# A change to a kernel

A Trainium2 kernel in Tile. Each change is traced through the code before it is run; then its result is given, and at the end why.

## The inputs

From the reference program:

~~~python
kernel_name = 'mk_macaron_d1_jaxref_r4_2dcbd9'
~~~

The reference program's inputs, by name, type and shape:

~~~text
L0_attn_x: float32 [8, 512, 512]
L0_attn_Wq: float32 [512, 1024]
L0_attn_Wk: float32 [512, 256]
L0_attn_Wv: float32 [512, 128]
L0_attn_Wo: float32 [512, 512]
L0_attn_lq1: float32 [16, 32]
L0_attn_lq2: float32 [16, 32]
L0_attn_lk1: float32 [16, 32]
L0_attn_lk2: float32 [16, 32]
L0_attn_rms_w: float32 [32]
L0_ffn_router_w: float32 [512, 16]
L0_ffn_router_b: float32 [16]
L0_ffn_expert_w: float32 [512, 512]
L0_ffn_expert_b: float32 [512]
~~~

## The kernel

This version passes the check below.

~~~python
from contextlib import ExitStack
from types import SimpleNamespace
import concourse.bass as bass
import concourse.tile as tile
from concourse import mybir
from concourse._compat import with_exitstack
from concourse.masks import make_identity
F32 = mybir.dt.float32
I32 = mybir.dt.int32
AF = mybir.ActivationFunctionType
ALU = mybir.AluOpType
AX = mybir.AxisListType
PSUM = bass.MemoryType.PSUM
P = 128
B, S, E = 8, 512, 512
NT = B * S // P
TPB = S // P
EC = E // P
H, KVH, D = 16, 4, 32
R = H // KVH
NEXP = 16
TOPK = B * S // NEXP
LAM_INIT = 0.8 - 0.6 * 1.0
LN_EPS = 1e-5
RMS_EPS = 1e-8
BIG = 1e30
C_COSQ, C_SINQ, C_COSK, C_SINK = 0, S, 2 * S, 3 * S
C_SWAP = 4 * S
C_BLK = C_SWAP + P
C_LOW = C_BLK + P
C_SEG = C_LOW + P
C_ALL = C_SEG + B
@with_exitstack
def macaron_kernel(
    ctx: ExitStack,
    tc: tile.TileContext,
    x: bass.AP,
    wq: bass.AP,
    wk: bass.AP,
    wv: bass.AP,
    wo: bass.AP,
    lq1: bass.AP,
    lq2: bass.AP,
    lk1: bass.AP,
    lk2: bass.AP,
    rms_w: bass.AP,
    router_w: bass.AP,
    router_b: bass.AP,
    expert_w: bass.AP,
    expert_b: bass.AP,
    consts: bass.AP,
    out: bass.AP,
):
    nc = tc.nc
    xt = x.rearrange("b (i p) e -> b p i e", p=P)
    outt = out.rearrange("b (i p) e -> b p i e", p=P)
    keep = ctx.enter_context(tc.tile_pool(name="keep", bufs=1))
    x_sb = [keep.tile([P, TPB, E], F32, name=f"x{b}", tag=f"x{b}") for b in range(B)]
    rb_sb = keep.tile([P, NEXP], F32, name="rb_sb")
    nc.gpsimd.dma_start(rb_sb, router_b.partition_broadcast(P))
    cst = keep.tile([P, 2 * S], F32, name="cst")
    cosk, sink = cst[:, :S], cst[:, S:]
    ident = keep.tile([P, P], F32, name="ident")
    make_identity(nc, ident)
    mpos = keep.tile([P, S], F32, name="mpos")
    nc.gpsimd.memset(mpos, 0.0)
    nc.gpsimd.affine_select(
        out=mpos, in_=mpos, compare_op=ALU.is_ge, fill=BIG, base=S - P, pattern=[[-1, S]],
        channel_multiplier=1,
    )
    hsum = keep.tile([P, 4], F32, name="hsum")
    nc.gpsimd.memset(hsum, 1.0 / D)
    for base, mult in ((0, 1), (D - 1, -1)):
        nc.gpsimd.affine_select(
            out=hsum, in_=hsum, compare_op=ALU.is_ge, fill=0.0, base=base,
            pattern=[[-D * mult, 4]], channel_multiplier=mult,
        )
    ln_eps = keep.tile([P, 1], F32, name="ln_eps")
    nc.gpsimd.memset(ln_eps, LN_EPS)
    sum4 = keep.tile([P, NEXP], F32, name="sum4")
    def pool(name, side):
        stack = ExitStack()
        p = stack.enter_context(tc.tile_pool(name=name, bufs=1, side=side, reuse_waits="tile"))
        return SimpleNamespace(tile=p.tile, close=stack.close)
    banks = ctx.enter_context(tc.tile_pool(name="ps", bufs=1, space=PSUM))
    turns = {}
    def bank(of, name, shape=(P, S)):
        n = turns[of] = turns.get(of, -1) + 1
        return banks.tile(list(shape), F32, name=name, tag=f"b{of[n % len(of)]}")
    MISC = (6, 7)
    PRE_UPDATES = {4: 2, 5: 1, 6: 1, 7: 1, 8: 1, 9: 1, 10: 1, 11: 2, 12: 2, 13: 3, 14: 3, 15: 3, 16: 3, 17: 4}
    PRE_PRODUCTS = {0: 4, 5: 3}
    EARLY = [
        ((0, 0, 1, 1), 1, (2, 2, 3, 3), (3, 3, 4, 4), 5, 6, (5, 6, 7, 8)),
        ((2, 2, 3, 3), 4, (5, 5, 6, 6), (6, 7, 7, 8), 9, 10, (9, 10, 11, 11)),
    ]
    DRAIN = (0, 0, 1, 1, 1, 1, 2, 2, 2, 2, 1, 1, 1)
    ctx.enter_context(tc.manual_schedule())
    tiny = ctx.enter_context(tc.tile_pool(name="tiny", bufs=2))
    wpool = pool("weights", "left")
    wq_sb = wpool.tile([P, EC, 2 * H * D], F32, name="wq_sb")
    wk_sb = wpool.tile([P, EC, 2 * KVH * D], F32, name="wk_sb")
    wv_sb = wpool.tile([P, EC, KVH * D], F32, name="wv_sb")
    wo_sb = keep.tile([P, 2, 2, E], F32, name="wo_sb")
    rms_sb = keep.tile([P, 1], F32, name="rms_sb")
    over = keep.tile([P, 2, 4, R], F32, name="over")
    nc.gpsimd.memset(over, -1.0)
    neglam = over.rearrange("p g (q a) r -> p (g q) a r", a=2)[:, :, 1, :]
    def load_weights():
        nc.sync.dma_start(cst, consts[:, C_COSK:C_SWAP])
        nc.sync.dma_start(wk_sb, wk.rearrange("(c p) n -> p c n", p=P))
        nc.sync.dma_start(wv_sb, wv.rearrange("(c p) n -> p c n", p=P))
        nc.sync.dma_start(wq_sb, wq.rearrange("(c p) n -> p c n", p=P))
        for g in range(KVH):
            nc.sync.dma_start(
                rms_sb[g * D : (g + 1) * D, :], rms_w.rearrange("(d o) -> d o", o=1)
            )
        wo_v = wo.rearrange("(rh rl gp par d) n -> par rh d gp rl n", rh=2, rl=2, gp=2, par=2)
        for par in range(2):
            for rh in range(2):
                p0 = (2 * par + rh) * D
                for gp in range(2):
                    nc.sync.dma_start(wo_sb[p0 : p0 + D, gp], wo_v[par, rh, :, gp])
    lsum = [keep.tile([P, H], F32, name=f"lsum{n}", tag=f"lsum{n}") for n in range(2)]
    lqk = {}
    def lambda_load(n, a, c):
        def do(pool):
            lqk[n] = [pool.tile([P, H, D], F32, name=f"l{m}t{n}", tag=f"l{m}t") for m in "qk"]
            nc.sync.dma_start(lqk[n][0], a.partition_broadcast(P))
            nc.sync.dma_start(lqk[n][1], c.partition_broadcast(P))
        return do
    def lambda_products(n):
        return lambda pool: nc.gpsimd.tensor_mul(lqk[n][0], lqk[n][0], lqk[n][1])
    def lambda_sums(n):
        return lambda pool: nc.vector.tensor_reduce(lsum[n], lqk[n][0], AX.X, ALU.add)
    def lambda_exp(n):
        return lambda pool: nc.scalar.activation(lsum[n], lsum[n], AF.Exp)
    def lambda_end(wp):
        nc.gpsimd.tensor_sub(lsum[1], lsum[1], lsum[0])
        nc.gpsimd.tensor_scalar(
            neglam, lsum[1].rearrange("p (g r) -> p g r", r=R), -LAM_INIT, None, ALU.add
        )
    def scale_wo_rows(wp):
        nc.gpsimd.tensor_scalar(rms_sb, rms_sb, 1.0 - LAM_INIT, None, ALU.mult)
    def scale_wo(q):
        def do(wp):
            nc.gpsimd.tensor_scalar(
                wo_sb[:, q // 2, q % 2], wo_sb[:, q // 2, q % 2], rms_sb, None, ALU.mult
            )
        return do
    prepare = {
        0: [lambda_load(0, lq1, lk1)],
        2: [lambda_products(0)],
        3: [lambda_sums(0), lambda_load(1, lq2, lk2)],
        4: [lambda_exp(0)],
        5: [lambda_products(1), scale_wo_rows],
        6: [lambda_sums(1), scale_wo(0), scale_wo(1)],
        7: [lambda_exp(1), lambda_end, scale_wo(2), scale_wo(3)],
    }
    def ffn(f):
        home, at = {}, {}
        buf, mvs, rstds, nmrs, xns, tps, lgps, lgT, lgs, held = ({} for _ in range(10))
        def new(kind, name, shape, dtype=F32, tag=None, **kw):
            return home[kind].tile(list(shape), dtype, name=f"{name}{f}", tag=tag or kind, **kw)
        def load():
            held["rwp"] = new("we", "rwp", [P, EC, 32], tag="rwp")
            nc.vector.memset(held["rwp"], 0.0)
            nc.sync.dma_start(
                held["rwp"][:, :, :NEXP], router_w.rearrange("(c p) n -> p c n", p=P)
            )
            held["we"] = new("we", "we", [P, EC, E])
            nc.sync.dma_start(held["we"], expert_w.rearrange("(c p) n -> p c n", p=P))
        def load_bias():
            held["eb"] = new("we", "eb", [P, E], tag="eb")
            nc.sync.dma_start(held["eb"], expert_b.partition_broadcast(P))
        def load_choice():
            held["sel"] = new("sel", "sel", [P, C_ALL - C_BLK])
            nc.sync.dma_start(held["sel"], consts[:, C_BLK:])
        def stats_tile(b, i):
            if i == 0:
                mvs[b] = tiny.tile([P, TPB, 2], F32, name=f"mv{f}_{b}", tag="mv")
            s6 = tiny.tile([P, 6], F32, name=f"s6{f}_{b}_{i}", tag="s6")
            nc.vector.bn_stats(s6, x_sb[b][:, i, :])
            nc.vector.bn_aggr(mvs[b][:, i, :], s6)
        def stats_root(b):
            rstds[b] = tiny.tile([P, TPB], F32, name=f"rstd{f}_{b}", tag="rstd", bufs=3)
            nc.scalar.activation(rstds[b], mvs[b][:, :, 1], AF.Ln, bias=ln_eps)
            nc.scalar.activation(rstds[b], rstds[b], AF.Exp, scale=-0.5)
        def stats_shift(b):
            nmrs[b] = tiny.tile([P, TPB], F32, name=f"nmr{f}_{b}", tag="nmr", bufs=3)
            nc.vector.scalar_tensor_tensor(
                nmrs[b], mvs[b][:, :, 0], -1.0, rstds[b], ALU.mult, ALU.mult
            )
        def stats(b):
            for i in range(TPB):
                stats_tile(b, i)
            stats_root(b)
            stats_shift(b)
        def normalise(b, tiles=range(TPB), engine=nc.gpsimd):
            first = None
            for i in tiles:
                xns[b, i] = new("xn", f"xn{b}_{i}_", [P, E], bufs=4)
                ins = engine.tensor_scalar(
                    xns[b, i], x_sb[b][:, i, :], rstds[b][:, i : i + 1], nmrs[b][:, i : i + 1],
                    ALU.mult, ALU.add,
                )
                first = first or ins
            return first
        def turn_pe(b, i):
            tps[b, i] = bank(at["tp"], f"tp{f}_{b}_{i}")
            xn = xns.pop((b, i))
            for c in range(EC):
                nc.tensor.transpose(
                    tps[b, i][:, c * P : (c + 1) * P], xn[:, c * P : (c + 1) * P], ident
                )
        def turn_put(b, i):
            if b not in buf:
                buf[b] = new(f"y{b}", f"y{b}_", [P, TPB, E])
            nc.scalar.copy(buf[b][:, i, :], tps.pop((b, i)))
        def turn(b, tiles):
            for i in tiles:
                turn_pe(b, i)
                turn_put(b, i)
        def logits_pe(b):
            lgps[b] = bank(at["lgp"], f"lgp{f}_{b}")
            xT = buf[b].rearrange("p i (c t) -> p c i t", c=EC)
            for c in range(EC):
                nc.tensor.matmul(
                    lgps[b][32 * c : 32 * (c + 1), :], held["rwp"][:, c, :], xT[:, c], start=True,
                    stop=True, tile_position=(0, 32 * c),
                )
        def logits_put(b):
            lgT[b] = new("lgT", f"lgT{b}_", [P, S], bufs=2)
            nc.scalar.copy(lgT[b], lgps.pop(b))
        def sums_pe(b):
            lgs[b] = bank(at["lg"], f"lg{f}_{b}", [P, TPB, NEXP])
            for i in range(TPB):
                nc.tensor.matmul(
                    lgs[b][:, i, :], lgT[b][:, i * P : (i + 1) * P], sum4, start=True, stop=True
                )
        def sums_put(b):
            if "l" not in held:
                held["l"] = new("l", "l", [P, B, TPB, NEXP])
            nc.vector.tensor_tensor(
                held["l"][:, b], lgs.pop(b), rb_sb.unsqueeze(1).to_broadcast([P, TPB, NEXP]),
                ALU.add,
            )
        products = [(b, i, c) for b in range(B) for i in range(TPB) for c in range(EC)]
        def product():
            b, i, c = products.pop(0)
            if c == 0:
                held["yps"] = bank(at["y"], f"yps{f}_{b}_{i}")
            nc.tensor.matmul(
                held["yps"], buf[b][:, i, c * P : (c + 1) * P], held["we"][:, c, :],
                start=(c == 0), stop=(c == EC - 1),
            )
            return (b, i, held["yps"]) if c == EC - 1 else None
        def product_put(b, i, yps):
            nc.scalar.copy(buf[b][:, i, :], yps)
        def product_bias(b, i):
            return nc.gpsimd.tensor_tensor(buf[b][:, i, :], buf[b][:, i, :], held["eb"], ALU.add)
        def expert(count):
            for _ in range(count):
                done = product() if products else None
                if done:
                    product_put(*done)
                    product_bias(*done[:2])
        def softmax(h):
            if h == 0:
                held["mx"] = new("mx", "mx", [P, B, TPB])
                held["pr"] = new("pr", "pr", [P, TPB, B, NEXP])
            s = slice(4 * h, 4 * h + 4)
            l, m = held["l"][:, s], held["mx"][:, s]
            l3 = l.rearrange("p b i n -> p (b i) n")
            m2 = m.rearrange("p b i -> p (b i)")
            ml = m2.unsqueeze(2).to_broadcast([P, 16, NEXP])
            nc.vector.tensor_reduce(m2, l3, AX.X, ALU.max)
            nc.vector.tensor_tensor(l3, l3, ml, ALU.subtract)
            nc.scalar.activation(l3, l3, AF.Exp)
            nc.vector.tensor_reduce(m2, l3, AX.X, ALU.add)
            nc.vector.reciprocal(m2, m2)
            nc.vector.tensor_tensor(
                held["pr"][:, :, s].rearrange("p i b n -> p b i n"), l,
                m.unsqueeze(3).to_broadcast([P, 4, TPB, NEXP]), ALU.mult,
            )
        def arrive(b, soon=-1):
            def first():
                turn(b, (0, 1))
                if b > 0:
                    expert(2)
            def second():
                turn(b, (2, 3))
                ahead = 2 if b > soon else 1
                if b + ahead < B:
                    stats(b + ahead)
                if b + 1 < B:
                    normalise(b + 1)
                if b > 0:
                    expert(1)
            def third():
                logits_pe(b)
                logits_put(b)
                expert(1 if b > 0 else 4)
                sums_pe(b)
                sums_put(b)
                if b == soon:
                    stats(b + 2)
                if b == 5:
                    softmax(0)
            return first, second, third
        def search(per_bit, behind):
            blk, low = held["sel"][:, :P], held["sel"][:, P : 2 * P]
            seg = held["sel"][:, C_SEG - C_BLK : C_SEG - C_BLK + B]
            softmax(1)
            expert(6)
            tp = bank(at["tp"], f"tps{f}", [P, TPB, P])
            for i in range(TPB):
                nc.tensor.transpose(
                    tp[:, i, :], held["pr"][:, i].rearrange("p b n -> p (b n)"), ident
                )
            expert(2)
            st = new("st", "sT", [P, S])
            nc.vector.tensor_copy(st, tp.rearrange("p i t -> p (i t)"))
            thr = tiny.tile([P, 1], I32, name=f"thr{f}", tag="thr", bufs=1)
            nc.vector.memset(thr, 0)
            gt = new("gt", "gt", [P, S])
            for bit in range(29, -1, -1):
                cand = tiny.tile([P, 1], I32, name=f"cand{f}_{bit}", tag="cand")
                nc.vector.tensor_scalar(cand, thr, 1 << bit, None, ALU.bitwise_or)
                cnt = tiny.tile([P, 1], F32, name=f"cnt{f}_{bit}", tag="cnt")
                nc.vector.tensor_scalar(
                    gt, st, cand.bitcast(F32), None, ALU.is_ge, ALU.add, accum_out=cnt
                )
                tot = bank(at["tot"], f"tot{f}_{bit}", [P, 1])
                nc.tensor.matmul(tot, blk, cnt, start=True, stop=True)
                expert(per_bit[bit % len(per_bit)])
                ge = tiny.tile([P, 1], I32, name=f"ge{f}_{bit}", tag="ge")
                nc.vector.tensor_scalar(ge, tot, TOPK - 0.5, None, ALU.is_ge)
                nc.vector.scalar_tensor_tensor(
                    thr, ge, bit, thr, ALU.logical_shift_left, ALU.bitwise_or
                )
            tf = thr.bitcast(F32)
            cg = tiny.tile([P, 1], F32, name=f"cg{f}", tag="cg", bufs=1)
            ce = tiny.tile([P, 1], F32, name=f"ce{f}", tag="ce", bufs=1)
            eq = new("eq", "eq", [P, S])
            nc.vector.tensor_scalar(eq, st, tf, None, ALU.is_equal, ALU.add, accum_out=ce)
            nc.vector.tensor_scalar(gt, st, tf, None, ALU.is_gt, ALU.add, accum_out=cg)
            expert(behind[0])
            tot = bank(at["tot"], f"tote{f}", [P, 1])
            nc.tensor.matmul(tot, low, ce, start=True, stop=False)
            nc.tensor.matmul(tot, blk, cg, start=False, stop=True)
            expert(behind[1])
            rank = new("rank", "rank", [P, S])
            nc.vector.tensor_tensor_scan(rank, eq, eq, 0.0, ALU.add, ALU.max)
            nc.vector.tensor_tensor(rank, rank, eq, ALU.mult)
            nc.vector.scalar_tensor_tensor(gt, st, tf, st, ALU.is_ge, ALU.mult)
            need = tiny.tile([P, 1], F32, name=f"need{f}", tag="need", bufs=1)
            nc.vector.tensor_scalar(need, tot, -1.0, float(TOPK), ALU.mult, ALU.add)
            nc.vector.tensor_scalar(need, need, 0.0, None, ALU.max)
            nc.vector.scalar_tensor_tensor(gt, rank, need, gt, ALU.is_le, ALU.mult)
            cps = bank(at["tot"], f"cps{f}", [P, TPB, B])
            for i in range(TPB):
                nc.tensor.matmul(
                    cps[:, i, :], gt[:, i * P : (i + 1) * P], seg, start=True, stop=True
                )
            held["wt"] = tiny.tile([P, TPB, B], F32, name=f"wt{f}", tag="wt", bufs=1)
            nc.vector.tensor_scalar(held["wt"], cps, 0.5, None, ALU.mult)
        def update(b, i):
            nc.vector.scalar_tensor_tensor(
                x_sb[b][:, i, :], buf[b][:, i, :], held["wt"][:, i, b : b + 1],
                x_sb[b][:, i, :], ALU.mult, ALU.add,
            )
        return SimpleNamespace(**{n: v for n, v in locals().items() if n != "f"})
    def attention(f0, f1, home, first_end, projections_end, drain):
        QSCALE = -1.0 / float(D) ** 0.5
        def misc(name):
            return bank(MISC, name)
        def norm_steps(at, b, st):
            mv = tiny.tile([P, TPB, 2], F32, name=f"mv{b}", tag="a_mv", bufs=1)
            rstd = tiny.tile([P, TPB], F32, name=f"rstd{b}", tag="a_rstd", bufs=1)
            nmr = tiny.tile([P, TPB], F32, name=f"nmr{b}", tag="a_nmr", bufs=1)
            hs, ps = {}, {}
            def stats(i):
                s6 = tiny.tile([P, 6], F32, name=f"s6_{b}_{i}", tag="a_s6")
                nc.vector.bn_stats(s6, x_sb[b][:, i, :])
                nc.vector.bn_aggr(mv[:, i, :], s6)
            def scale():
                nc.scalar.activation(rstd, mv[:, :, 1], AF.Ln, bias=ln_eps)
                nc.scalar.activation(rstd, rstd, AF.Exp, scale=-0.5)
            def shift():
                nc.vector.scalar_tensor_tensor(
                    nmr, mv[:, :, 0], -1.0, rstd, ALU.mult, ALU.mult
                )
            def apply(i):
                where, tag = home["h"]
                hs[i] = where.tile([P, E], F32, name=f"h{b}_{i}", tag=tag, bufs=2)
                return nc.gpsimd.tensor_scalar(
                    hs[i], x_sb[b][:, i, :], rstd[:, i : i + 1], nmr[:, i : i + 1],
                    ALU.mult, ALU.add,
                )
            def turn(i):
                ps[i] = misc(f"htp{b}_{i}")
                for c in range(EC):
                    nc.tensor.transpose(
                        ps[i][:, c * P : (c + 1) * P], hs[i][:, c * P : (c + 1) * P], ident
                    )
            def put(i):
                if i == 0:
                    st["hT"] = home["hT"].tile([P, EC, S], F32, name=f"hT{b}", tag="hT")
                nc.scalar.copy(
                    st["hT"][:, :, i * P : (i + 1) * P],
                    ps[i].rearrange("p (c t) -> p c t", c=EC),
                )
            for i in range(TPB):
                at((0, 0, 3, 3)[i], "dve", lambda i=i: stats(i))
                at((6, 7, 8, 9)[i], "pool", lambda i=i: apply(i))
                at((7, 8, 10, 10)[i], "short", lambda i=i: turn(i))
                at((7, 8, 10, 10)[i], "act mid", lambda i=i: put(i))
            at(4, "act", scale)
            at(5, "mid", shift)
        def value_steps(at, o, b, st):
            t = {}
            def pe(h):
                if h == 0:
                    t["ps"] = misc(f"vps{b}")
                for i in (2 * h, 2 * h + 1):
                    for c in range(EC):
                        nc.tensor.matmul(
                            t["ps"][:, i * P : (i + 1) * P],
                            st["hT"][:, c, i * P : (i + 1) * P], wv_sb[:, c, :],
                            start=(c == 0), stop=(c == EC - 1),
                        )
            def act():
                st["v"] = home["v"].tile([P, TPB, KVH * D], F32, name=f"v{b}", tag="v", bufs=2)
                nc.scalar.copy(st["v"].rearrange("p i d -> p (i d)"), t["ps"])
            at(o, "long", lambda: (pe(0), pe(1)))
            at(o + 1, "act mid", act)
        def rope_steps(at, o, b, gp, n, st):
            name = f"r{b}_{gp}_{n}"
            c0 = gp * P if n == 0 else (gp * R + n - 1) * P
            w = wk_sb if n == 0 else wq_sb
            t = {}
            def pe(h):
                if h == 0:
                    t["ps"] = misc(f"{name}_ps")
                for c in (2 * h, 2 * h + 1):
                    nc.tensor.matmul(
                        t["ps"], w[:, c, c0 : c0 + P], st["hT"][:, c, :],
                        start=(c == 0), stop=(c == EC - 1),
                    )
            def dve():
                f = 1.0 if n == 0 else QSCALE
                out = home[f"kq{gp}"].tile([P, S], F32, name=name, tag=f"kq{gp}_{n}")
                st["kq"][gp][n] = out
                nc.vector.scalar_tensor_tensor(out, t["ps"], f, cosk, ALU.mult, ALU.mult)
                by = home["by"].tile([P, S], F32, name=f"{name}_by", tag="by", bufs=2)
                nc.vector.scalar_tensor_tensor(by, t["ps"], -f, sink, ALU.mult, ALU.mult)
                t["sw"] = home["sw"].tile([P, S], F32, name=f"{name}_sw", tag="sw", bufs=2)
                to = t["sw"].rearrange("(h two) t -> two h t", two=2)
                of = by.rearrange("(h two) t -> two h t", two=2)
                for two in range(2):
                    nc.sync.dma_start(to[two], of[1 - two])
            def pool():
                out = st["kq"][gp][n]
                return nc.gpsimd.tensor_add(out, out, t["sw"])
            at(o, "long", lambda: (pe(0), pe(1)))
            at(o + 1, "mid", dve)
            at(o + 2, "pool", pool)
        def finish_steps(at, os, b, i, st):
            name = f"f{b}_{i}"
            t = {}
            def square():
                t["sq"] = home["sq"].tile([P, 4, P], F32, name=f"{name}_sq", tag="sq", bufs=2)
                t["u"] = tiny.tile([P, H], F32, name=f"{name}_u", tag="u")
                z2 = st["z2"][:, i * H : (i + 1) * H]
                nc.scalar.activation(t["sq"], st["aT"][i], AF.Square)
                nc.scalar.activation(t["u"], z2, AF.Square, scale=RMS_EPS**0.5)
            def sums():
                t["ss"] = misc(f"{name}_ss")
                for c in range(4):
                    nc.tensor.matmul(
                        t["ss"][:, c * 4 : (c + 1) * 4], t["sq"][:, c, :], hsum,
                        start=True, stop=True,
                    )
            def add_eps():
                nc.vector.tensor_tensor(t["u"], t["u"], t["ss"][:, :H], ALU.add)
            def root():
                nc.scalar.activation(t["u"], t["u"], AF.Ln)
                nc.scalar.activation(t["u"], t["u"], AF.Exp, scale=-0.5)
            def turn():
                t["f"] = misc(f"{name}_f")
                for c in range(4):
                    for q in range(4):
                        nc.tensor.matmul(
                            t["f"][q * D : (q + 1) * D, c * P : (c + 1) * P],
                            t["u"][:, 4 * c + q : 4 * c + q + 1].to_broadcast([P, D]), ident,
                            start=True, stop=True, tile_position=(0, q * D),
                        )
            def norm():
                t["an"] = home["sq"].tile([P, 4, P], F32, name=f"{name}_an", tag="sq", bufs=2)
                nc.vector.tensor_tensor(
                    t["an"], st["aT"][i], t["f"].rearrange("p (c q) -> p c q", c=4), ALU.mult
                )
            def pe(h):
                if h == 0:
                    t["o"] = misc(f"{name}_o")
                for c in (2 * h, 2 * h + 1):
                    nc.tensor.matmul(
                        t["o"], t["an"][:, c, :], wo_sb[:, c // 2, c % 2, :],
                        start=(c == 0), stop=(c == 3),
                    )
            def residual():
                nc.vector.tensor_add(x_sb[b][:, i, :], x_sb[b][:, i, :], t["o"])
            o0, o1, o2, o3, o4 = os
            at(o0, "act", square)
            at(o1, "short", sums)
            at(o1, "dve", add_eps)
            at(o1, "act", root)
            at(o3, "short", turn)
            at(o3, "dve", norm)
            at(o4, "long", lambda: (pe(0), pe(1)))
            at(o4 + 1, "mid", residual)
        def scores(u):
            i, n = u["i"], u["n"]
            kq = u["st"]["kq"][u["gp"]]
            u["sc"] = [
                bank((j,), f"sc{u['id']}_{j}")
                for j in range(4)
            ]
            for r, head in enumerate(u["heads"]):
                for j in range(4):
                    nc.tensor.matmul(
                        u["sc"][j][:, r * n : (r + 1) * n],
                        kq[1 + head][j * D : (j + 1) * D, i * P : (i + 1) * P],
                        kq[0][j * D : (j + 1) * D, :n], start=True, stop=True,
                    )
        def energies(u, js):
            n, nr = u["n"], u["nr"]
            if js[0] == 0:
                u["e"] = home["e"].tile([P, 4, S], F32, name=f"e{u['id']}", tag="e", bufs=2)
                u["nb"] = tiny.tile([P, 4 * R], F32, name=f"nb{u['id']}", tag="nb", bufs=4)
                u["z"] = tiny.tile([P, 2, 4 * R], F32, name=f"z{u['id']}", tag="z", bufs=4)
            for j in js:
                for r in range(nr):
                    c = j * nr + r
                    nc.vector.tensor_tensor_reduce(
                        out=u["e"][:, j, r * n : (r + 1) * n],
                        in0=u["sc"][j][:, r * n : (r + 1) * n], in1=mpos[:, S - n :],
                        scale=1.0, scalar=3e38, op0=ALU.add, op1=ALU.min,
                        accum_out=u["nb"][:, c : c + 1],
                    )
        def exps(u):
            n, nr = u["n"], u["nr"]
            for j in range(4):
                for r in range(nr):
                    c = j * nr + r
                    e = u["e"][:, j, r * n : (r + 1) * n]
                    nc.scalar.activation(
                        e, e, AF.Exp, bias=u["nb"][:, c : c + 1], scale=-1.0,
                        accum_out=u["z"][:, 0, c : c + 1],
                    )
        def factors(u):
            nr, h = u["nr"], u["heads"]
            z1 = u["z"][:, 1, : 4 * nr]
            nc.vector.reciprocal(z1, u["z"][:, 0, : 4 * nr])
            z1 = z1.rearrange("p (j r) -> p j r", j=4)
            nc.vector.tensor_tensor(
                z1, z1, over[:, u["gp"], :, h[0] : h[-1] + 1 : 2 if nr == 2 else 1], ALU.mult
            )
        def weigh(u):
            n, nr = u["n"], u["nr"]
            if nr == R:
                z = u["z"][:, :, : 4 * nr].rearrange("p k (q a r) -> p k q a r", q=2, a=2)
                fac = tiny.tile([P, 2, R], F32, name=f"fac{u['id']}", tag="fac")
                nc.gpsimd.tensor_tensor(fac, z[:, 1, :, 1, :], z[:, 0, :, 0, :], ALU.mult)
                for par in range(2):
                    e = u["e"][:, 2 * par + 1, :].rearrange("p (r n) -> p r n", r=nr)
                    nc.gpsimd.tensor_tensor(
                        e, e, fac[:, par, :].unsqueeze(2).to_broadcast([P, R, n]), ALU.mult
                    )
            else:
                for par in range(2):
                    j = 2 * par + 1
                    for r in range(nr):
                        c = j * nr + r
                        e = u["e"][:, j, r * n : (r + 1) * n]
                        nc.gpsimd.tensor_scalar(
                            e, e, u["z"][:, 1, c : c + 1], u["z"][:, 0, c - nr : c - nr + 1],
                            ALU.mult, ALU.mult,
                        )
            ed = u["e"].rearrange("p (q a) s -> p q a s", a=2)[:, :, 1, : nr * n]
            ed = ed.rearrange("p q (r n) -> p q r n", r=nr)[:, :, :, n - P :]
            for e in (ed[:, :, 0],) if nr == 1 else (ed[:, 0], ed[:, 1]):
                nc.gpsimd.affine_select(
                    out=e, in_=e, compare_op=ALU.is_ge, fill=-BIG, base=0,
                    pattern=[[0, max(nr, 2)], [-1, P]], channel_multiplier=1,
                )
        def difference(u):
            n, nr = u["n"], u["nr"]
            u["t"] = home["t"].tile([P, 2, S], F32, name=f"t{u['id']}", tag="t", bufs=3)
            u["nm"] = tiny.tile([P, 2, R], F32, name=f"nm{u['id']}", tag="nm", bufs=4)
            for par in range(2):
                for r in range(nr):
                    s = slice(r * n, (r + 1) * n)
                    u["diff"] = nc.vector.tensor_tensor_reduce(
                        out=u["t"][:, par, s], in0=u["e"][:, 2 * par, s],
                        in1=u["e"][:, 2 * par + 1, s],
                        scale=u["z"][:, 1, 2 * par * nr + r : 2 * par * nr + r + 1], scalar=3e38,
                        op0=ALU.add, op1=ALU.min, accum_out=u["nm"][:, par, r : r + 1],
                    )
        def exps2(u):
            n, nr, gp, i = u["n"], u["nr"], u["gp"], u["i"]
            z2 = u["st"]["z2"]
            for par in range(2):
                for r, rr in enumerate(u["heads"]):
                    col = i * H + (gp * 2 + rr % 2) * 4 + par * 2 + rr // 2
                    t = u["t"][:, par, r * n : (r + 1) * n]
                    nc.scalar.activation(
                        t, t, AF.Exp, bias=u["nm"][:, par, r : r + 1], scale=-1.0,
                        accum_out=z2[:, col : col + 1],
                    )
        def turn_pe(u):
            n, nr, i = u["n"], u["nr"], u["i"]
            if u["first"]:
                u["unit"]["eT"] = home["eT"].tile(
                    [P, 2, i + 1, u["width"], P], F32, name=f"eT{u['id']}", tag="eT",
                    bufs=2,
                )
            u["tp"] = [
                bank((4 + par,), f"tp{u['id']}_{par}")
                for par in range(2)
            ]
            for par in range(2):
                for c in range(i + 1):
                    for r in range(nr):
                        o = (c * nr + r) * P
                        nc.tensor.transpose(
                            u["tp"][par][:, o : o + P],
                            u["t"][:, par, r * n + c * P : r * n + (c + 1) * P], ident,
                        )
        def turn_copy(u, par):
            nr, i = u["nr"], u["i"]
            w0 = 0 if u["first"] else nr
            o = u["unit"]["eT"][:, par, :, w0 : w0 + nr, :]
            s = u["tp"][par][:, : (i + 1) * nr * P].rearrange(
                "p (c r t) -> p c r t", c=i + 1, r=nr
            )
            if par == 0:
                nc.vector.tensor_copy(o, s)
            else:
                nc.scalar.copy(o, s)
        def values_pe(u):
            i, gp, w = u["i"], u["gp"], u["width"] // 2
            eT, v = u["unit"]["eT"], u["st"]["v"]
            av = misc(f"av{u['id']}")
            u["av"] = av
            for c in range(i + 1):
                for par in range(2):
                    g = 2 * gp + par
                    for rh in range(2):
                        p0 = (2 * par + rh) * D
                        nc.tensor.matmul(
                            av[p0 : p0 + D, : w * P], v[:, c, g * D : (g + 1) * D],
                            eT[:, par, c, w * rh : w * (rh + 1), :].rearrange(
                                "p r t -> p (r t)"
                            ),
                            start=(c == 0), stop=(c == i), tile_position=(0, p0),
                        )
        def values_out(u):
            gp, i, w = u["gp"], u["i"], u["width"] // 2
            c0 = 2 * gp + u["heads"][0] % 2
            if c0 == 0:
                u["st"]["aT"][i] = home["aT"].tile(
                    [P, 4, P], F32, name=f"aT{u['id']}", tag=f"aT{i}"
                )
            nc.vector.tensor_copy(
                u["st"]["aT"][i][:, c0 : c0 + w, :].rearrange("p r t -> p (r t)"),
                u["av"][:, : w * P],
            )
        slots = {}
        def placer(k0):
            return lambda o, slot, fn: slots.setdefault((k0 + o, slot), []).append(fn)
        def fill(k, slot, after=None):
            for fn in slots.pop((k, slot), ()):
                first = fn()
                if after is not None:
                    tc.add_manual_dep(
                        first.ins, after.ins.name,
                        mybir.DependencyInfo(
                            mybir.DependencyClass.Sync, mybir.DependencyReason.DATA
                        ),
                        reason="order",
                    )
        def new_batch():
            return dict(kq=[{}, {}], aT={})
        blocks = []
        starts = []
        for b in range(B):
            for gp in range(2):
                starts.append(len(blocks))
                for i in range(TPB):
                    for unit in (
                        [[(0, 1, 2, 3)]], [[(0, 2)], [(1, 3)]], [[(0,), (2,)], [(1,), (3,)]],
                    )[min(i, 2)]:
                        info = {}
                        for heads in unit:
                            blocks.append(dict(
                                id=f"{b}_{gp}_{i}_{heads[0]}", b=b, gp=gp, i=i,
                                n=(i + 1) * P, nr=len(heads), heads=heads, unit=info,
                                width=len(heads) * len(unit), first=heads is unit[0],
                                last=heads is unit[-1],
                            ))
        K = len(blocks)
        starts.append(K)
        sts = {}
        def plan(ph):
            b, gp = divmod(ph, 2)
            at = placer(starts[ph])
            if gp == 0:
                if b < B:
                    for n, o in enumerate((0, 0, 1, 2, 3)):
                        rope_steps(at, o, b, 1, n, sts[b])
                    if b + 1 < B:
                        sts[b + 1] = new_batch()
                        norm_steps(at, b + 1, sts[b + 1])
                if b > 0:
                    finish_steps(at, (0, 1, 1, 4, 5), b - 1, 2, sts[b - 1])
                    finish_steps(at, (3, 5, 6, 7, 8), b - 1, 3, sts[b - 1])
            else:
                if b + 1 < B:
                    for n, o in enumerate((0, 0, 1, 2, 4)):
                        rope_steps(at, o, b + 1, 0, n, sts[b + 1])
                    value_steps(at, 2, b + 1, sts[b + 1])
                finish_steps(at, (4, 5, 5, 7, 9), b, 0, sts[b])
                finish_steps(at, (6, 7, 8, 9, 10), b, 1, sts[b])
                if b == B - 1:
                    for n, os in enumerate(EARLY):
                        early_steps(at, n, *os)
        def early_steps(at, b, o_stats, o_root, o_norm, o_turn, o_logits, o_sums, o_prod):
            done = {}
            for i in range(TPB):
                at(o_stats[i], "dve", lambda i=i: f1.stats_tile(b, i))
                at(o_norm[i], "pool", lambda i=i: f1.normalise(b, (i,)))
                at(o_turn[i], "short", lambda i=i: f1.turn_pe(b, i))
                at(o_turn[i], "act mid", lambda i=i: f1.turn_put(b, i))
                def products(i=i):
                    done[i] = [f1.product() for c in range(EC)][-1]
                at(o_prod[i], "long", products)
                at(o_prod[i] + 1, "act mid", lambda i=i: f1.product_put(*done[i]))
                at(o_prod[i] + 1, "pool", lambda i=i: f1.product_bias(b, i))
            at(o_root, "act", lambda: f1.stats_root(b))
            at(o_root + 1, "mid", lambda: f1.stats_shift(b))
            at(o_logits, "short", lambda: f1.logits_pe(b))
            at(o_logits, "act mid", lambda: f1.logits_put(b))
            at(o_sums, "short", lambda: f1.sums_pe(b))
            at(o_sums, "dve", lambda: f1.sums_put(b))
        sts[0] = new_batch()
        order = ("short", "long", "act mid", "mid", "dve", "act", "pool")
        pre = placer(-20)
        norm_steps(pre, 0, sts[0])
        for n in range(R + 1):
            rope_steps(pre, 12 + n, 0, 0, n, sts[0])
        updates = [(b, i) for b in range(1, B) for i in range(TPB)]
        def update_some(count):
            for _ in range(min(count, len(updates))):
                f0.update(*updates.pop(0))
        for o, count in PRE_UPDATES.items():
            pre(o, "dve", lambda count=count: update_some(count))
        for o, count in PRE_PRODUCTS.items():
            pre(o, "short", lambda count=count: f0.expert(count))
        for k in range(-20, -2):
            for slot in order:
                fill(k, slot)
        assert not updates and not f0.products
        first_end()
        value_steps(placer(-2), 0, 0, sts[0])
        for k in (-2, -1):
            for slot in order:
                fill(k, slot)
        for k in range(K + 13):
            u = blocks[k] if k < K else None
            u1, uE, u2, u3 = (blocks[k - d] if 0 <= k - d < K else None for d in (1, 2, 3, 4))
            if k in starts:
                ph = starts.index(k)
                if ph == 2 * B - 1:
                    projections_end()
                plan(ph)
                if ph < 2 * B and ph % 2 == 0:
                    sts[ph // 2]["z2"] = tiny.tile(
                        [P, TPB * H], F32, name=f"z2_{ph // 2}", tag="z2"
                    )
            if u is not None:
                u["st"] = sts[u["b"]]
            if k == 0:
                scores(u)
            if u2 is not None:
                turn_pe(u2)
            if u3 is not None and u3["last"]:
                values_pe(u3)
            fill(k, "short")
            if u1 is not None:
                factors(u1)
                weigh(u1)
            if u is not None:
                energies(u, (0,))
            if u is not None:
                energies(u, (1, 2, 3))
            if k + 1 < K:
                blocks[k + 1]["st"] = sts[blocks[k + 1]["b"]]
                scores(blocks[k + 1])
            if uE is not None:
                exps2(uE)
            if u is not None:
                exps(u)
            fill(k, "act mid")
            fill(k, "mid")
            if u2 is not None:
                turn_copy(u2, 0)
            if u2 is not None:
                turn_copy(u2, 1)
            fill(k, "long")
            if u3 is not None and u3["last"]:
                values_out(u3)
            fill(k, "dve")
            if u1 is not None:
                difference(u1)
            fill(k, "act")
            fill(k, "pool", after=u1 and u1["diff"])
            if k >= K:
                drain(k - K)
        assert not slots, list(slots)
    f0, f1 = ffn(0), ffn(1)
    Y = [f"y{b}" for b in range(B)]
    SMALL = ("xn", "lgT", "l", "mx", "pr")
    CHOICE = ("st", "gt", "eq", "rank", "sel")
    first_y, first_b, first_s = (
        pool("first_y", "right"), pool("first_b", "right"), pool("first_s", "left")
    )
    f0.home.update(dict.fromkeys([*Y[1:], "we"], first_y), y0=first_b)
    f0.home.update(dict.fromkeys(SMALL + CHOICE, first_s))
    f0.at.update(tp=(0, 1), y=(2, 3, 4), lgp=(5,), lg=(6,), tot=(7,))
    nc.scalar.preload_act_table_set("natural_log_exp_and_others")
    for i in range(TPB):
        nc.sync.dma_start(x_sb[0][:, i, :], xt[0][:, i, :])
    f0.load()
    for b in range(1, B):
        nc.sync.dma_start(x_sb[b], xt[b])
        if b == 2:
            f0.load_bias()
    f0.load_choice()
    load_weights()
    nc.gpsimd.tensor_copy(sum4, ident[:, :NEXP])
    for j in range(1, 4):
        nc.gpsimd.tensor_tensor(sum4, sum4, ident[:, 32 * j : 32 * j + NEXP], ALU.add)
    f0.stats(0)
    f0.normalise(0, (0, 1), nc.vector)
    f0.normalise(0, (2, 3))
    for b in range(B):
        for part in f0.arrive(b, soon=1):
            part()
        for fn in prepare.get(b, ()):
            fn(first_s)
    f0.search((2, 3), (2, 4))
    for i in range(TPB):
        f0.update(0, i)
    first_s.close()
    first_b.close()
    proj = pool("proj", "left")
    home = dict(
        hT=proj, kq0=proj, by=proj, sw=proj, h=(proj, "sw")
    )
    opened = {}
    def first_end():
        first_y.close()
        opened["out"], opened["blocks"] = pool("out", "right"), pool("blocks", "right")
        home.update(aT=opened["out"], sq=opened["out"], h=(opened["out"], "sq"))
        home.update(dict.fromkeys(("kq1", "v", "e", "t", "eT"), opened["blocks"]))
    def projections_end():
        proj.close()
        wpool.close()
        opened["early"] = pool("early", "left")
        f1.home.update(dict.fromkeys([*Y[:3], "we", *SMALL], opened["early"]))
        f1.at.update(tp=MISC, y=MISC, lgp=MISC, lg=MISC)
        f1.load()
        f1.load_bias()
    def blocks_end():
        opened["blocks"].close()
        opened["late"] = pool("late", "right")
        f1.home.update(dict.fromkeys([*Y[3:], *CHOICE], opened["late"]))
        f1.load_choice()
    rest = [part for b in range(len(EARLY), B) for part in f1.arrive(b)]
    def drain(k):
        if k == 0:
            f1.at.update(tp=(0, 1), y=(2, 3))
        b = len(EARLY) + k
        if k < 2:
            for i in range(TPB):
                f1.stats_tile(b, i)
        if 0 < k < 3:
            f1.stats_root(b - 1)
            f1.stats_shift(b - 1)
        if k == 1:
            f1.normalise(b - 1)
        if k == 4:
            blocks_end()
            f1.at.update(lgp=(4,), lg=(5,))
        for _ in range(DRAIN[k]):
            rest.pop(0)()
    attention(f0, f1, home, first_end, projections_end, drain)
    f1.at.update(y=(2, 3, 6), tot=(7,))
    for part in rest:
        part()
    f1.search((2,), (0, 2))
    f1.expert(len(f1.products))
    for b in range(B):
        part = 1 if b in (0, B - 1) else 2
        for i in range(TPB):
            f1.update(b, i)
            if i % part == part - 1:
                tiles = slice(i + 1 - part, i + 1)
                (nc.sync if i % (2 * part) < part else nc.scalar).dma_start(
                    outt[b][:, tiles, :], x_sb[b][:, tiles, :]
                )
    for name in ("late", "out", "early"):
        opened[name].close()
_OUT = ((B, S, E), "float32")
def _constants():
    import numpy as np
    c = np.zeros((P, C_ALL), np.float32)
    p = np.arange(P)
    theta = (1.0 / np.float32(10000.0) ** (np.arange(0, 2 * D, 2, dtype=np.float32) / np.float32(2 * D))).astype(np.float32)
    ang = np.arange(S, dtype=np.float32)[None, :] * theta[(p % (2 * D)) // 2][:, None]
    cos, sin = np.cos(ang), np.sin(ang)
    sin = np.where(p % 2 == 0, -1.0, 1.0)[:, None].astype(np.float32) * sin
    neg = np.float32(-1.0 / np.sqrt(D))
    c[:, C_COSQ : C_COSQ + S], c[:, C_SINQ : C_SINQ + S] = neg * cos, neg * sin
    c[:, C_COSK : C_COSK + S], c[:, C_SINK : C_SINK + S] = cos, sin
    c[p, C_SWAP + (p ^ 1)] = 1.0
    same = p[:, None] % NEXP == p[None, :] % NEXP
    c[:, C_BLK : C_BLK + P] = same
    c[:, C_LOW : C_LOW + P] = same & (p[:, None] // NEXP < p[None, :] // NEXP)
    c[p, C_SEG + p // NEXP] = 1.0
    return c
def kernel(**inputs):
    import numpy as np
    import concourse.bacc as bacc
    from concourse.bass_utils import run_bass_kernel_spmd
    a = {n: np.asarray(v) for n, v in inputs.items()}
    wq = a["L0_attn_Wq"].reshape(E, 2, 2, R, 2 * D).transpose(0, 1, 3, 2, 4).reshape(E, 2 * H * D)
    wo = a["L0_attn_Wo"].reshape(KVH, R, D, E).transpose(1, 0, 2, 3).reshape(E, E)
    arrays = {
        "x": a["L0_attn_x"],
        "wq": wq,
        "wk": a["L0_attn_Wk"],
        "wv": a["L0_attn_Wv"],
        "wo": wo,
        "lq1": a["L0_attn_lq1"],
        "lq2": a["L0_attn_lq2"],
        "lk1": a["L0_attn_lk1"],
        "lk2": a["L0_attn_lk2"],
        "rms_w": a["L0_attn_rms_w"],
        "router_w": a["L0_ffn_router_w"],
        "router_b": a["L0_ffn_router_b"],
        "expert_w": a["L0_ffn_expert_w"],
        "expert_b": a["L0_ffn_expert_b"],
        "consts": _constants(),
    }
    arrays = {f"in_{n}_dram": np.ascontiguousarray(v) for n, v in arrays.items()}
    nc = bacc.Bacc("TRN2", target_bir_lowering=False, num_devices=1)
    args = [
        nc.dram_tensor(n, v.shape, mybir.dt.from_np(v.dtype), kind="ExternalInput").ap()
        for n, v in arrays.items()
    ]
    args.append(
        nc.dram_tensor("out_dram", _OUT[0], mybir.dt.from_np(np.dtype(_OUT[1])), kind="ExternalOutput").ap()
    )
    with tile.TileContext(nc) as tc:
        macaron_kernel(tc, *args)
    r = run_bass_kernel_spmd(nc, [arrays], core_ids=[0])
    return r.results[0]["out_dram"]
~~~

## The check

Each version is built for the chip and then run in the instruction-level simulator with its race detector on. The run must end, and the outputs must be finite and agree with the reference within bounds. A version can fail by a data race, a semaphore race, a deadlock, NaN or inf, wrong values, a read of memory that it has not written, or a refusal by the build. The simulator fills memory that was never written with NaN and refuses most reads of bytes that still belong to an earlier tile. Tile gives a tile its slot at its first write; tiles of one tag take their slots in the order in which the code first writes them, while other ready work may be reordered; a deadlock over slots is found when the kernel is built. The race detector takes semaphore waits and drains, with what follows from them, as order. Queue order serves between TensorE's matmuls and transposes, except in the row-tile case below; on another engine it does not order a compute instruction's write after an earlier compute instruction's read, whatever the distance. It also counts as data races, when nothing orders them, two engines on one PSUM bank and 32-partition quadrant, reads included; two matmuls from different row tiles of one tiling mode into one bank and quadrant; and two Pool instructions in which different Q7 cores both read or both write the same 16 partitions, the cores being counted from each operand's start partition. A wait on an engine's compute instruction covers its earlier compute instructions. Most reads of SBUF or PSUM bytes last written under another tensor's name are refused, padding included.

## Change 1, to the kernel above

~~~diff
--- before.py
+++ after.py
@@ -68,13 +68,22 @@
         out=mpos, in_=mpos, compare_op=ALU.is_ge, fill=BIG, base=S - P, pattern=[[-1, S]],
         channel_multiplier=1,
     )
-    hsum = keep.tile([P, 4], F32, name="hsum")
+    hsum = keep.tile([P, 32], F32, name="hsum")
     nc.gpsimd.memset(hsum, 1.0 / D)
     for base, mult in ((0, 1), (D - 1, -1)):
         nc.gpsimd.affine_select(
             out=hsum, in_=hsum, compare_op=ALU.is_ge, fill=0.0, base=base,
-            pattern=[[-D * mult, 4]], channel_multiplier=mult,
+            pattern=[[-D * mult, 32]], channel_multiplier=mult,
         )
+    spread = keep.tile([P, 4, 4, D], F32, name="spread")
+    nc.gpsimd.tensor_copy(
+        spread,
+        ident.rearrange("p (c k) -> p c k", c=4)[:, :, :4].unsqueeze(3).to_broadcast([P, 4, 4, D]),
+    )
+    idle = keep.tile([P, 1], F32, name="idle")
+    nc.vector.tensor_reduce(
+        idle, ident.rearrange("p (c k) -> p c k", c=4)[:, :, 4:], AX.XY, ALU.add
+    )
     ln_eps = keep.tile([P, 1], F32, name="ln_eps")
     nc.gpsimd.memset(ln_eps, LN_EPS)
     sum4 = keep.tile([P, NEXP], F32, name="sum4")
@@ -319,11 +328,11 @@
                     tp[:, i, :], held["pr"][:, i].rearrange("p b n -> p (b n)"), ident
                 )
             expert(2)
-            st = new("st", "sT", [P, S])
+            st = new("xn", "sT", [P, S], bufs=4)
             nc.vector.tensor_copy(st, tp.rearrange("p i t -> p (i t)"))
             thr = tiny.tile([P, 1], I32, name=f"thr{f}", tag="thr", bufs=1)
             nc.vector.memset(thr, 0)
-            gt = new("gt", "gt", [P, S])
+            gt = new("xn", "gt", [P, S], bufs=4)
             for bit in range(29, -1, -1):
                 cand = tiny.tile([P, 1], I32, name=f"cand{f}_{bit}", tag="cand")
                 nc.vector.tensor_scalar(cand, thr, 1 << bit, None, ALU.bitwise_or)
@@ -342,7 +351,7 @@
             tf = thr.bitcast(F32)
             cg = tiny.tile([P, 1], F32, name=f"cg{f}", tag="cg", bufs=1)
             ce = tiny.tile([P, 1], F32, name=f"ce{f}", tag="ce", bufs=1)
-            eq = new("eq", "eq", [P, S])
+            eq = new("xn", "eq", [P, S], bufs=4)
             nc.vector.tensor_scalar(eq, st, tf, None, ALU.is_equal, ALU.add, accum_out=ce)
             nc.vector.tensor_scalar(gt, st, tf, None, ALU.is_gt, ALU.add, accum_out=cg)
             expert(behind[0])
@@ -350,7 +359,7 @@
             nc.tensor.matmul(tot, low, ce, start=True, stop=False)
             nc.tensor.matmul(tot, blk, cg, start=False, stop=True)
             expert(behind[1])
-            rank = new("rank", "rank", [P, S])
+            rank = new("xn", "rank", [P, S], bufs=4)
             nc.vector.tensor_tensor_scan(rank, eq, eq, 0.0, ALU.add, ALU.max)
             nc.vector.tensor_tensor(rank, rank, eq, ALU.mult)
             nc.vector.scalar_tensor_tensor(gt, st, tf, st, ALU.is_ge, ALU.mult)
@@ -479,23 +488,25 @@
                 t["ss"] = misc(f"{name}_ss")
                 for c in range(4):
                     nc.tensor.matmul(
-                        t["ss"][:, c * 4 : (c + 1) * 4], t["sq"][:, c, :], hsum,
-                        start=True, stop=True,
-                    )
-            def add_eps():
-                nc.vector.tensor_tensor(t["u"], t["u"], t["ss"][:, :H], ALU.add)
+                        t["ss"][32 * c : 32 * (c + 1), :P], hsum, t["sq"][:, c, :],
+                        start=True, stop=False, tile_position=(0, 32 * c),
+                    )
+                for c in range(4):
+                    nc.tensor.matmul(
+                        t["ss"][32 * c : 32 * c + 4, :P], t["u"][:, 4 * c : 4 * c + 4], ident,
+                        start=False, stop=True, tile_position=(0, 32 * c),
+                    )
             def root():
-                nc.scalar.activation(t["u"], t["u"], AF.Ln)
-                nc.scalar.activation(t["u"], t["u"], AF.Exp, scale=-0.5)
+                r = t["sq"][:, 0, :]
+                nc.scalar.activation(r, t["ss"][:, :P], AF.Ln, bias=idle)
+                nc.scalar.activation(r, r, AF.Exp, scale=-0.5)
             def turn():
                 t["f"] = misc(f"{name}_f")
                 for c in range(4):
-                    for q in range(4):
-                        nc.tensor.matmul(
-                            t["f"][q * D : (q + 1) * D, c * P : (c + 1) * P],
-                            t["u"][:, 4 * c + q : 4 * c + q + 1].to_broadcast([P, D]), ident,
-                            start=True, stop=True, tile_position=(0, q * D),
-                        )
+                    nc.tensor.matmul(
+                        t["f"][:, c * P : (c + 1) * P], spread[:, c].rearrange("p q d -> p (q d)"),
+                        t["sq"][:, 0, :], start=True, stop=True,
+                    )
             def norm():
                 t["an"] = home["sq"].tile([P, 4, P], F32, name=f"{name}_an", tag="sq", bufs=2)
                 nc.vector.tensor_tensor(
@@ -514,7 +525,6 @@
             o0, o1, o2, o3, o4 = os
             at(o0, "act", square)
             at(o1, "short", sums)
-            at(o1, "dve", add_eps)
             at(o1, "act", root)
             at(o3, "short", turn)
             at(o3, "dve", norm)
@@ -564,7 +574,7 @@
             z1 = u["z"][:, 1, : 4 * nr]
             nc.vector.reciprocal(z1, u["z"][:, 0, : 4 * nr])
             z1 = z1.rearrange("p (j r) -> p j r", j=4)
-            nc.vector.tensor_tensor(
+            nc.gpsimd.tensor_tensor(
                 z1, z1, over[:, u["gp"], :, h[0] : h[-1] + 1 : 2 if nr == 2 else 1], ALU.mult
             )
         def weigh(u):
@@ -832,7 +842,7 @@
     f0, f1 = ffn(0), ffn(1)
     Y = [f"y{b}" for b in range(B)]
     SMALL = ("xn", "lgT", "l", "mx", "pr")
-    CHOICE = ("st", "gt", "eq", "rank", "sel")
+    CHOICE = ("sel",)
     first_y, first_b, first_s = (
         pool("first_y", "right"), pool("first_b", "right"), pool("first_s", "left")
     )
~~~

### Trace

1. The hunks in order.
 - `hsum` grows from [P,4] to [P,32]. New `keep` tiles are `spread` [P,4,4,32] and `idle` [P,1].
 - `st`, `gt`, `eq` and `rank` move to tag `xn` (bufs=4).
 - `sums` now writes `ss[32c:32c+32,:128]` and then adds `u` into four rows per quadrant. `add_eps` goes.
 - `root` runs on ScalarE from `ss` into `sq[:,0]`. `turn` uses `spread` in four matmuls.
 - The `factors` multiply moves from VectorE to GpSimd.
 - `CHOICE` shrinks to `sel`.

2. Values in `hsum`. The first select keeps p-32j >= 0 and the second keeps 31-p+32j >= 0. Column 0 holds 1/32 on partitions 0-31 and column 3 on 96-127. Columns 4 and 31 need p >= 128 and p >= 992, so they are zero. Every element is written by the memset.

3. `spread[p,c,q,d] = ident[p,32c+q]` has all 2048 bytes per partition written by one Pool copy with a step-0 input. `idle` sums the ident columns whose index mod 32 is at least 4: it gives 0 for p%32 < 4 and 1 otherwise. Both are written before use, and neither operand is in PSUM.

4. Do the accumulation bits hold in `sums`? For c=0 the matmul `start=True, stop=False` clears bank x quadrant 0 and writes rows 0-31. For c=3 it does the same in quadrant 3. The later `start=False` matmuls write rows 32c..32c+3, columns 0-127, whose bits are set. The Trainium skill's PSUM page makes the zero region one bank times the quadrants written, so c=1 does not disturb c=0. All have row position 0 with K=128, hence no row-tile conflict. The sum for row 32c+q is mean square plus eps*z^2, which matches the old column 4c+q.

5. Is Ln(0) reached? Rows 4-31 of each quadrant are 0 from the zero columns of `hsum`. `bias=idle` makes them Ln(1)=0, then Exp gives 1. `turn` multiplies these rows by zeros of `spread`. Output row 32q+d, block c, is r[32c+q], the old meaning. No NaN comes from here.

6. `xn` slots in `search`: all four xn tiles of batch 7 were read by `turn_pe` before. `st`, `gt`, `eq` and `rank` take exactly four slots and no fifth follows. In run 1 they sit in `early`, which closes last. This closes.

7. `sq` tag, two slots, with lifetimes now running to `turn`. Phase gp=0: sqA at k0 and sqB at k3. turn A at k4 short frees sqA, and anA is at k4 dve. pe at k5 long frees anA, and h0 at k6 pool takes that slot from the free pool. At k7 short both h0 and sqB are read out, then anB and h1 come. Phase gp=1: sqC k4, sqD k6, turn C k7, anC k7, pe k9 long, turn D k9, anD k9 dve. A slot is free each time.

8. Space, attention phase, bytes per partition.
 - keep: 65536+64+4096+512+2048+128+32+64+8192+32+128+128+2048+32 = 83040.
 - tiny: about 2528.
 - out: 12288.
 - blocks: 10240+4096+16384+12288+16384 = 59392.
 - early: 24576+512+8192+2048+8192+4096+2048+128+2048 = 51840.
 The sum with `early` is 209088 against about 212,800, so it fits by about 3,700. With wpool 22528 and proj 26624 in place of `early` it is 206400. `first_s` lost 8192 and the first phase stands near 206048.

9. `factors` on Pool: `z1` is written by the VectorE reciprocal, then by Pool in place, then read by Pool in `weigh` and by VectorE in `difference`. These are tracked tile accesses on the same partitions, and `difference` already waited on `weigh`. All operands are in SBUF. No cycle arises.

10. Who releases the `ss` bank now? Formerly `add_eps` on VectorE, slot "dve". Now it is `at(o1, "act", root)` on ScalarE, which comes after "act mid" of the same k. Banks come from `bank(MISC, ...)`: 6 and 7 strictly alternate, one tile per tag (`bufs=1`). Ordinary trips: gp=0 k1 has `ss` in short and one rope in long, two allocations. gp=0 k5 has `ss` and `o`. Both are harmless. gp=1 k7 for b<7 has turn C and sums D only.

11. The last phase, b=7, gp=1, also places EARLY. At k0+5: sums C is n, `logits_pe` n+1, product n+2 in long. The product waits for root C, but `product_put` is at k0+6, after root C. That closes.

12. Same phase at k0+7, slot "short", in placement order. Finish i=0 with (4,5,5,7,9) gives `turn`, bank n. Finish i=1 with (6,7,8,9,10) gives `sums`, bank n+1. EARLY[1] has o_turn (6,7,7,8), so `turn_pe(1,1)` takes n+2, the bank of `f`, and `turn_pe(1,2)` takes n+3, the bank of `ss`. `at["tp"]` is `MISC`, the same tuple key, so the alternation is unbroken.

13. Can `turn_pe(1,2)` obtain its bank? It needs the reader of `ss`, `root` of finish i=1, placed at k0+7 "act". ScalarE meets `at(o_turn[i], "act mid", ... turn_put)` for i=2 at the same k first. `turn_put(1,2)` waits for `turn_pe(1,2)`; `turn_pe(1,2)` waits for `root`; `root` stands behind `turn_put(1,2)` on ScalarE. The body is under `tc.manual_schedule()`, which fixes each engine's order, and the PSUM skill page calls the ScalarE queue strict FIFO. The ring is closed.

14. Does the older release avoid it? `add_eps` and `norm` were on VectorE. The VectorE work before them at that k (`factors`, `energies`, `turn_copy(u2, 0)`) needs only TensorE work ahead of the short slot and work of earlier steps. So TensorE was freed by VectorE, and `turn_put` then ran. Bank n is still freed by `norm` on VectorE; only bank n+1 changed hands.

15. Forecast: arithmetic, space and the PSUM bits hold. The fault expected is a slot cycle on a MISC bank in the last attention phase, k0+7, certain if ScalarE keeps the written order and found at build time. The remaining doubt is whether the scheduler could move `root` ahead of `turn_put`.

Verdict before the run: it deadlocks (chance of passing: 15 in 100).

### Result

The version deadlocked.

~~~text
DeadlockException: Deadlock detected!
Tile tp1_1_2_14279 (needed by I-14280, InstMatmult from kernel.py::222) is waiting for a slot of tag 'b7' of pool 'ps' (bufs=1); all of that tag's slots are held by f7_1_ss_14265.
If the tiles on a line above must be live at the same time, raise bufs= for their tag or give some of them another tag.
  line 987, in kernel: with tile.TileContext(nc) as tc:
~~~

## Trying a fix

Steps 12 and 13 found this ring: `tp1_1_2` waits for tag `b7`, held by `f7_1_ss`, whose ScalarE `root` stands behind `turn_put(1,2)`. `root` cannot simply join "act mid": `sums` there needs `product_put(0,1)` first. Turning tile 2 one step later keeps both orders.

~~~diff
--- before.py
+++ after.py
@@ -102,5 +102,5 @@
     EARLY = [
         ((0, 0, 1, 1), 1, (2, 2, 3, 3), (3, 3, 4, 4), 5, 6, (5, 6, 7, 8)),
-        ((2, 2, 3, 3), 4, (5, 5, 6, 6), (6, 7, 7, 8), 9, 10, (9, 10, 11, 11)),
+        ((2, 2, 3, 3), 4, (5, 5, 6, 6), (6, 7, 8, 8), 9, 10, (9, 10, 11, 11)),
     ]
     DRAIN = (0, 0, 1, 1, 1, 1, 2, 2, 2, 2, 1, 1, 1)
~~~

At k0+7 the order becomes `f`, `ss`, tile 1's turn, then product (0,2), which waits for `root` but feeds only the next step's `product_put`. At k0+8 tile 2's turn waits for that put, which precedes its own. The number of bank turns and the tile lifetimes' space are unchanged; logits still come at k0+9. The remaining risk is a later fault hidden by this one, such as a race in `sums`. Chance of passing: 82 in 100.

The patched version passed the check.

The run confirms the builder accepts turning tile 2 at k0+8, and that the check finds no further fault; the patched version was not run on a chip. The patch cures the fault for the check by a real reordering. Everything that change 1 set out to do stays. Given up is the chance for tile 2's transposes to fill offset 7; offset 8 now carries tiles 2 and 3.

## Why change 1 failed

The deciding rule comes from the code: one buffer per bank tag, and `tc.manual_schedule()` keeping each engine's written order. A bank's last reader must therefore not stand behind a ScalarE step that needs the bank's next tile. Before the change `add_eps` on VectorE released the bank, and no VectorE work ahead of it waited for a later `MISC` tile.

On a chip. The build stops while the instructions are being ordered, so no program exists and nothing reaches a chip.

The trace in hindsight. Steps 12 and 13 decided it, naming the waiting tile and the tile that holds its bank. The result settles the doubt of step 15: the builder did not move `root` ahead of `turn_put`.

Step 10 is false in its count: "`ss` in short and one rope in long, two allocations". `values_pe` also takes a `MISC` bank at that offset, since the block four back, the ninth of the previous phase, is a last one. That makes three. "gp=0 k5 has `ss` and `o`" leaves out an `av` in the same way. Neither slip touches offset 7 of the last phase, where the block four back is not last and no `av` is allocated. The space sums of step 8 recount to 209088 and 206400, and the patched version leaves them as they are.

To carry over. When the last reader of a single-buffered PSUM tile moves to another engine under a manual schedule, list the allocations of that bank in written order. Then check that nothing ahead of the new reader on its engine waits for the bank's next tile, or for work queued behind that tile's first write, including in the phase that adds extra work.
